# A change to a kernel

A Trainium2 kernel in raw Bass. Each change is traced through the code before it is run; then its result is given, and at the end why.

## The inputs

From the reference program:

~~~python
kernel_name = 'mk_gnn_resnorm_d4_gnn_r8_5e785b'
~~~

The reference program's inputs, by name, type and shape:

~~~text
x: float32 [1024, 512]
src: int32 [32768]
dst: int32 [32768]
L0_gnn_weight: float32 [512, 512]
L0_gnn_bias: float32 [512]
L1_gnn_W1: float32 [512, 512]
L1_gnn_b1: float32 [512]
L1_gnn_W2: float32 [512, 512]
L1_gnn_b2: float32 [512]
L1_gnn_W3: float32 [512, 512]
L1_gnn_b3: float32 [512]
L2_gnn_Wq: float32 [512, 512]
L2_gnn_bq: float32 [512]
L2_gnn_Wk: float32 [512, 512]
L2_gnn_bk: float32 [512]
L2_gnn_Wv: float32 [512, 512]
L2_gnn_bv: float32 [512]
L3_gnn_W1: float32 [512, 512]
L3_gnn_b1: float32 [512]
L3_gnn_W2: float32 [512, 512]
L3_gnn_b2: float32 [512]
~~~

## The kernel

This version passes the check below. Parts that the changes do not touch are left out, as marked.

~~~python
from contextlib import ExitStack
import concourse.bass as bass
from concourse import mybir
ALU = mybir.AluOpType
ACT = mybir.ActivationFunctionType
AX = mybir.AxisListType
F32 = mybir.dt.float32
F32R = mybir.dt.float32r
BF16 = mybir.dt.bfloat16
I32 = mybir.dt.int32
I16 = mybir.dt.int16
U16 = mybir.dt.uint16
P = 128
EPS = 1e-5
NEG = -1000000.0
# ... lines 16 to 18 left out
WIN = 40
BY_DVE = 2
# ... lines 21 to 25 left out
HALF = 4
ZEROED = 5
def gnn_kernel(nc, x, src, dst, w0, b0, w1, b1, w2, b2, w3, b3, wq, bq, wk, bk, wv, bv, v1, c1, v2, c2, out):
    N, D = x.shape
    E = src.shape[0]
    NB = N // P
    FB = D // P
    G = E // (CPG * P)
# ... lines 34 to 36 left out
    SCALE = float(D) ** -0.5
    assert N + 2 * WIN <= APART and NB * APART <= 32768
    assert D == 512 and NB == 2 * HALF and G % BODY == 0 and BODY % SLOTS == 0 and KEYS <= 512 and G <= P
    with ExitStack() as ctx:
# ... lines 41 to 46 left out
        def at(name, start, shape, dt):
            return nc.alloc_sbuf_tensor_at(name, shape, dt, offset=start)
# ... lines 49 to 53 left out
        def sem(name):
            return ctx.enter_context(nc.semaphore(name))
        W = D * FB * 4
        at_adj = region(NB * N * 4)
        adj = at("adj", at_adj, [P, NB, N], F32R)
        hot_lo = at("hot_lo", at_adj, [P, SLOTS * CPG, P], BF16)
        hot_key = at("hot_key", at_adj + SLOTS * CPG * P * 2, [P, SLOTS * CPG, KEYS], BF16)
        count = sb("count", [P, NB, N + WIN], U16)
        xs = sb("xs", [P, NB, D], F32)
        r0 = region(2 * W)
        wfold = at("wfold", r0, [P, FB, D], F32)
        mfold = at("mfold", r0 + W, [P, FB, D], F32)
        y3_lo = at("y3_lo", r0, [P, NB, D], F32R)
        r1 = region(4 * W)
# ... lines 68 to 74 left out
        xt = at("xt", r1 + 2 * W, [P, FB, N], F32)
        y3_hi = at("y3_hi", r1 + 2 * W, [P, NB, D], F32R)
        r2 = region(4 * W)
# ... lines 78 to 84 left out
        w12t = at("w12t", r2 + 3 * W, [P, FB, D], F32)
        ya = (at("ya_hi", r2, [P, NB, D], F32R), at("ya_lo", r2 + 2 * W, [P, NB, D], F32R))
# ... lines 87 to 96 stand in the diff
        bits = at("bits", r3 + 2 * W + 4096, [G, 2, GE], I32)
        key_rows = at("key_rows", r3 + 2 * W + 8192, [G, 3, GE], F32)
# ... lines 99 to 104 left out
        vv = at("vv", r3, [P, NB, D], F32)
        tt = at("tt", r3 + 2 * W, [P, FB, N], F32)
        rest_l3 = at("rest_l3", r3, [P, NB, N], F32R)
# ... lines 108 to 113 stand in the diff
        fold_rows = nc.dram_tensor("fold_rows", [2, D], F32, kind="Internal").ap()
        degrees_kept = nc.dram_tensor("degrees_kept", [1, N], F32, kind="Internal").ap()
        bias0 = sb("bias0", [P, D], F32)
        bias3 = sb("bias3", [P, D], F32)
        biasv = sb("biasv", [P, D], F32)
# ... lines 119 to 123 left out
        ident = sb("ident", [P, P], F32)
# ... lines 125 to 140 left out
        tb = sb("tb", [P, FB], F32)
        gcol = sb("gcol", [P, FB, 2], F32)
        c0 = sb("c0", [P, FB + 1], F32)
        degs = sb("degs", [P, 2, NB], F32)
        degmax = sb("degmax", [P, 2], F32)
        dinv = sb("dinv", [P, 2, NB], F32)
# ... lines 147 to 152 left out
        rr = sb("rr", [P, NB], F32)
        peak = sb("peak", [P, 2, NB], F32)
        esum = sb("esum", [P, 2, NB], F32)
        bank = ctx.enter_context(nc.psum_tensor("bank", [P, 8, 512], F32))
# ... lines 157 to 159 left out
        w_in = {k: sem("w_in_" + k) for k in ("q", "k", "2", "3", "1", "v", "v1", "v2")}
        cols_in, rows_in = sem("cols_in"), sem("rows_in")
# ... lines 162 to 195 left out
        hi_set, lo_set = sem("hi_set"), sem("lo_set")
        hs_done = sem("hs_done")
        act_out, dve_out = sem("act_out"), sem("dve_out")
        var_set, rstd_set = sem("var_set"), sem("rstd_set")
# ... lines 200 to 207 stand in the diff
        probt_set = sem("probt_set")
        mixed = sem("mixed")
        mixed_out = sem("mixed_out")
# ... lines 211 to 249 left out
        def unit_bank(n):
            if n == NU - 1:
                return bank[:, HALF + 3, :]
            return bank[:, n % 4 + (HALF if n <= UA else 0), :]
# ... lines 254 to 267 stand in the diff
        def _(sp):
            sp.dma_start(edge_rows[:, 0, :], dst.rearrange("(g e) -> g e", e=GE)).then_inc(edges_in, 16)
            sp.dma_start(edge_rows[:, 1, :], src.rearrange("(g e) -> g e", e=GE)).then_inc(edges_in, 16)
# ... lines 271 to 290 left out
            sp.wait_ge(fold_kept, 16)
            for n, t in enumerate((fold1, fold2)):
                sp.dma_start(t[:], fold_rows[n, :].partition_broadcast(P)).then_inc(fold_in, 16)
            sp.wait_ge(row_out, 1)
            sp.dma_start(degrees_kept[:], deg_row[0:1, :]).then_inc(deg_kept, 16)
# ... lines 296 to 302 stand in the diff
            for j in range(NB - 1):
                sp.wait_ge(normed, 3 * NB + j + 1)
                sp.dma_start(out[j * P:(j + 1) * P, :], xs[:, j, :]).then_inc(stored, 16)
            for n, cols in enumerate((low_cols, high_cols)):
                sp.wait_ge(normed, 4 * NB + n)
# ... lines 308 to 310 left out
        def _(pool):
            chain = [0]
            def then(ins):
                chain[0] += 1
                ins.then_inc(pool_set, 1)
                pool.wait_ge(pool_set, chain[0])
# ... lines 317 to 332 left out
            for h in range(NB):
                own = slice(h * P, (h + 1) * P)
# ... lines 335 to 338 left out
                nc.gpsimd.tensor_tensor(sym[:, h, own], sym[:, h, own].bitcast(F32), ident[:],
                                        ALU.add).then_inc(sym_set, 1)
            for h in range(NB):
                own = slice(h * P, (h + 1) * P)
                pool.wait_ge(adj_copied, h + 1)
                nc.gpsimd.tensor_tensor(adj[:, h, own], adj[:, h, own].bitcast(F32), ident[:],
# ... lines 345 to 351 stand in the diff
            inverse_roots(0, 1)
            inverse_roots(1, HALF)
            pool.wait_ge(deg_set, 1)
            pool.wait_ge(deg_in, 16)
            nc.gpsimd.tensor_tensor(dinv[:, 1, :], degs[:, 1, :], mhalf[:], ALU.pow).then_inc(dinv_set, 1)
            inverse_roots(HALF, NB)
# ... lines 358 to 374 stand in the diff
                nc.gpsimd.tensor_tensor(xs[:, j, :], xs[:, j, :], biasc2[:], ALU.add).then_inc(biased, 1)
            inverse_roots(3 * NB, 4 * NB)
        @block.tensor
        def _(pe):
            def piece(m):
                n, k = ORDER[m]
                kind, f, h = UNITS[n]
                to = unit_bank(n)
# ... lines 383 to 386 left out
                first, last = k == 0, k == FB - 1
# ... lines 388 to 499 left out
            def rows_step(s, mat, y, lo_from, more=None, before={}):
                for k in range(NB):
# ... lines 502 to 506 left out
                    for b in range(HALF):
# ... lines 508 to 510 left out
                        to = bank[:, HALF * (s % 2) + b, :]
                        for m in [mat] + ([more] if more is not None else []):
                            for part in range(2):
                                mm = pe.matmul(to, m[:, k, j * P:(j + 1) * P], y[part][:, k, :],
                                               start=k == 0 and part == 0 and m is mat,
# ... lines 516 to 540 stand in the diff
                        pe.wait_ge(counted, 1)
# ... lines 542 to 552 stand in the diff
                else:
                    if s == 2 and b == 0:
                        pe.wait_ge(row_out, 1)
                    pe.wait_ge(*freed(s - 2, b))
            def by_cols(g):
                return lambda k, j: g[:, k, j * P:(j + 1) * P]
            def weight_step(s, half, g, w, g_from):
# ... lines 560 to 571 stand in the diff
            def degree_row(mat, first):
                for half in range(2):
# ... lines 574 to 583 left out
            def turn_step(s, half, norms):
                for f in range(FB):
                    bank_free(s, f)
                    for b in range(HALF):
                        j = HALF * half + b
                        pe.wait_ge(normed, norms + j + 1)
                        mm = pe.transpose(bank[:, HALF * (s % 2) + f, b * P:(b + 1) * P],
                                          xs[:, j, f * P:(f + 1) * P], ident[:])
                    mm.then_inc(hs_done, 1)
# ... lines 593 to 618 left out
            def layer1(mats):
                more = mats[1] if len(mats) > 1 else None
# ... lines 621 to 623 left out
                for s, y, lo_from in ((6, ya, 2 * NB), (8, yb, 3 * NB)):
                    for half in range(2):
                        rows_step(s + half, adj, y, lo_from, more)
            with pe.If(big < 1):
# ... lines 628 to 691 stand in the diff
                pe.wait_ge(rest_set, 2)
                layer3([adj, rest_l3])
        @block.scalar
        def _(act):
            def copy_unit(n):
                kind, f, h = UNITS[n]
                at_bank = unit_bank(n)
# ... lines 699 to 783 left out
            def copy_cols(s, half, to, bias=None):
                for f in range(FB):
                    act.wait_ge(hs_done, s * HALF + f + 1)
                    at_bank = bank[:, HALF * (s % 2) + f, :]
                    to_f = to[:, f, half * D:(half + 1) * D]
                    if bias is None:
                        nc.scalar.copy(to_f, at_bank).then_inc(act_out, 1)
                    else:
                        nc.scalar.activation(to_f, at_bank, ACT.Identity, bias=bias[:, f:f + 1]).then_inc(act_out, 1)
            def high(y, k, of):
                nc.scalar.activation(y[0][:, k, :], of, ACT.Copy, scale=dinv[:, 1, k:k + 1]).then_inc(hi_set, 1)
# ... lines 795 to 798 left out
            for half in range(2):
                for f in range(FB):
                    act.wait_ge(hs_done, (2 + half) * HALF + f + 1)
                    nc.scalar.copy(gt1[:, half * HALF:(half + 1) * HALF, f, :],
                                   bank[:, HALF * half + f, :].rearrange("p (b c) -> p b c", c=P)).then_inc(act_out, 1)
            for s, y, rows in ((4, ya, rows_a), (6, yb, rows_b)):
# ... lines 805 to 837 stand in the diff
            chain = [0]
            def then(ins):
                chain[0] += 1
                ins.then_inc(dve_set, 1)
                dve.wait_ge(dve_set, chain[0])
# ... lines 843 to 911 left out
            def low(n, y, of, scale):
                k = n % NB
                dve.wait_ge(hi_set, n + 1)
                V.scalar_tensor_tensor(out=y[1][:, k, :], in0=of, scalar=scale, in1=y[0][:, k, :].bitcast(F32),
                                       op0=ALU.mult, op1=ALU.subtract).then_inc(lo_set, 1)
# ... lines 917 to 920 left out
            for h in range(NB):
                dve.wait_ge(link_turned, h + 1)
                V.scalar_tensor_tensor(out=sym[:, h, :], in0=bank[:, HALF + h % 3, :].bitcast(BF16), scalar=0.0,
                                       in1=link[:, h, :], op0=ALU.add, op1=ALU.max,
                                       accum_out=degs[:, 0, h:h + 1]).then_inc(sym_max, 1)
# ... lines 926 to 929 left out
            dve.wait_ge(rows_in, 16 * 4)
            dve.wait_ge(unit_done, upto["xT"])
# ... lines 932 to 938 stand in the diff
            def added(n, s, of_bias, scale):
                j, b = n % NB, n % HALF
                dve.wait_ge(hs_done, HALF * s + b + 1)
                dve.wait_ge(biased, of_bias + j + 1)
                V.scalar_tensor_tensor(out=xs[:, j, :], in0=bank[:, HALF * (s % 2) + b, :],
                                       scalar=dinv[:, scale, j:j + 1], in1=xs[:, j, :],
                                       op0=ALU.mult, op1=ALU.add).then_inc(dve_out, 1)
            def residual(n, s, of_bias, scale):
                added(n, s, of_bias, scale)
# ... lines 948 to 954 stand in the diff
            def make_rest(rest, turn):
                for h in range(NB):
                    own = slice(h * P, (h + 1) * P)
                    V.tensor_tensor(rest[:, h, :], count[:, h, 0:N], adj[:, h, :].bitcast(F32),
                                    ALU.subtract).then_inc(rest_part, 1)
                    dve.wait_ge(rest_part, turn * NB + h + 1)
                    ins = V.tensor_tensor(rest[:, h, own], rest[:, h, own].bitcast(F32), ident[:], ALU.add)
# ... lines 962 to 968 left out
            then(V.tensor_reduce(degmax[0:1, 0:1], deg_row[0:1, :], AX.X, ALU.max))
            V.tensor_scalar(flags[0:1, 4:5], degmax[0:1, 0:1], float(EXACT), None, ALU.is_gt).then_inc(big_set, 1)
            dve.wait_ge(big_set, 1)
            big = dve.value_load(flags[0:1, 4:5], min_val=0, max_val=1)
            residual(0, 0, 0, 0)
            for j in range(1, HALF):
                residual(j, 0, 0, 0)
                normalise(j - 1)
            with dve.If(big > 0):
                dve.wait_ge(hs_done, 2 * HALF)
                make_rest(rest_l1, 0)
# ... lines 980 to 1000 left out
            for n, y, rows, fold in ((0, ya, rows_a, fold2), (1, yb, rows_b, fold1)):
                for k in range(NB + 1):
                    if k < NB:
                        dve.wait_ge(hs_done, (4 + 2 * n) * HALF + k + 1)
                        V.scalar_tensor_tensor(out=rows[:, k, :], in0=bank[:, k, :],
                                               scalar=dinv[:, 1, k:k + 1], in1=fold[:],
                                               op0=ALU.mult, op1=ALU.add).then_inc(dve_out, 1)
                    if k >= 1:
                        low((2 + n) * NB + k - 1, y, rows[:, k - 1, :], dinv[:, 1, k - 1:k])
            for j in range(NB):
                if j == HALF:
                    normalise(NB + HALF - 1)
                residual(NB + j, 8 + j // HALF, NB, 1)
# ... lines 1014 to 1073 stand in the diff
            def hidden_low(k):
                dve.wait_ge(hi_set, 5 * NB + k + 1)
                then(V.tensor_scalar(hidden[:, k % 4, :], hidden[:, k % 4, :], dinv[:, 1, k:k + 1], 0.0,
                                     ALU.mult, ALU.max))
# ... lines 1078 to 1101 stand in the diff
            V.tensor_scalar(veps[:, j:j + 1], mv[:, j, 1:2], EPS, None, ALU.add).then_inc(var_set, 1)
            dve.wait_ge(rstd_set, 4 * NB)
# ... lines 1104 to 1123 left out
~~~

## The check

Each version is built for the chip and then run in the instruction-level simulator with its race detector on. The run must end, and the outputs must be finite and agree with the reference within bounds. A version can fail by a data race, a semaphore race, a deadlock, NaN or inf, wrong values, a read of memory that it has not written, or a refusal by the build. The simulator fills memory that was never written with NaN and refuses most reads of bytes that still belong to an earlier tile. The race detector takes semaphore waits and drains, with what follows from them, as order. Queue order serves between TensorE's matmuls and transposes, except in the row-tile case below; on another engine it does not order a compute instruction's write after an earlier compute instruction's read, whatever the distance. It also counts as data races, when nothing orders them, two engines on one PSUM bank and 32-partition quadrant, reads included; two matmuls from different row tiles of one tiling mode into one bank and quadrant; and two Pool instructions in which different Q7 cores both read or both write the same 16 partitions, the cores being counted from each operand's start partition. A wait on an engine's compute instruction covers its earlier compute instructions. Most reads of SBUF or PSUM bytes last written under another tensor's name are refused, padding included.

## Change 1, to the kernel above

~~~diff
--- before.py
+++ after.py
@@ -87,10 +87,13 @@
         rows_a = at("rows_a", r2 + 2 * W, [P, NB, D], F32)
         gt1 = at("gt1", r2, [P, NB, FB, P], F32)
         gt3 = at("gt3", r2, [P, FB, N], F32)
-        score = at("score", r2, [P, 2, N], F32)
-        away = at("away", r2 + 2 * N * 4, [P, 2, N], F32)
-        probt = at("probt", r2 + 4 * N * 4, [P, 2, NB, P], F32)
+        score = at("score", r2, [P, 4, N], F32)
+        away = at("away", r2 + 4 * N * 4, [P, 2, N], F32)
         mask = at("mask", r2 + 6 * N * 4, [P, 2, N], BF16)
+        wv_sums = at("wv_sums", r2 + 2 * N * 4, [P, 3, 2, D // 2], F32)
+        m_sums = at("m_sums", r0, [P, 3, 2, D // 2], F32)
+        tt_sums = at("tt_sums", r0, [P, 3, 2, D], F32)
+        xt_sums = at("xt_sums", r1, [P, 3, 2, D], F32)
         r3 = region(4 * W)
         xw = at("xw", r3, [P, NB, D], F32)
         edge_rows = at("edge_rows", r3 + 2 * W, [G, 2, GE], I32)
@@ -108,6 +111,7 @@
         r4 = region(W)
         wv_sb = at("wv_sb", r4, [P, FB, D], F32)
         hidden = at("hidden", r4, [P, 4, D], F32)
+        probt = at("probt", r4, [P, 2, NB, P], F32)
         at_keys = region(2 * CPG * G * 4)
         edge_key = at("edge_key", at_keys, [P, 2, CPG * G], F32)
         grow = at("grow", at_keys, [2, D], F32)
@@ -200,8 +204,10 @@
         normed = sem("normed")
         biased = sem("biased")
         masks_set = sem("masks_set")
-        scored = sem("scored")
-        score_out = sem("score_out")
+        m_summed, wv_summed, xt_summed, tt_summed = sem("m_summed"), sem("wv_summed"), sem("xt_summed"), sem("tt_summed")
+        part_done = sem("part_done")
+        act_parts, dve_parts = sem("act_parts"), sem("dve_parts")
+        rr_set, mix_biased = sem("rr_set"), sem("mix_biased")
         peak_set = sem("peak_set")
         probs_set = sem("probs_set")
         probs_turned = sem("probs_turned")
@@ -254,14 +260,42 @@
         EAGER = NB - 4
         low_cols, high_cols = slice(0, D // 2), slice(D // 2, D)
         y3 = (y3_hi, y3_lo)
-        WHO = "DD" "AA" "DD" "DD" "DD" "ADA" "ADA" "AA" "DD" "AA" "DD"
+        WHO = "DD" "AA" "DD" "DD" "DD" "AA" "AA" "DD" "AA" "DD"
         def freed(s, b):
             who = WHO[s]
             n = HALF * WHO[:s].count(who) + b + 1
             return (act_out if who == "A" else dve_out), n
+        TILES = [h * HALF + i for i in range(HALF) for h in range(2)]
+        def tile_of(n):
+            return TILES[n % NB] if n // NB == 2 else n % NB
+        PARTS = [(of, n, m) for of in "tv" for m in ("M1", "M2") for n in range(2)]
+        PARTS += [(of, n, m) for of in "tv" for m in ("M6", "M7", "M5", "M3", "M4") for n in range(2)]
+        BEFORE_SCORES = len(PARTS)
+        PARTS += [("s", n, m) for m in ("M1", "M2", "M6", "M7", "M5", "M3", "M4") for n in range(2)]
+        PARTS += [("s", n, m) for n in (2, 3) for m in ("M1", "M2", "M6", "M7", "M5", "M3", "M4")]
+        part_at = {part: n + 1 for n, part in enumerate(PARTS)}
+        taken_at, taken = {}, {"A": 0, "D": 0}
+        for part in PARTS:
+            who = "A" if part[2] == "M1" else "D"
+            taken[who] += 2 if part[2] == "M5" else 1
+            taken_at[part] = who, taken[who]
+        def bank_of(part):
+            n = part_at[part] - 1
+            return n % 8 if n < BEFORE_SCORES else n % 4
+        def as_rows(of, at_bank):
+            return at_bank.rearrange("p (i c) -> p i c", i=2) if of == "v" else at_bank
+        def block_of(of, n, name):
+            h, w = int(name[2]) - 1, int(name[1]) - 1
+            if of == "t":
+                return tt[:, 2 * w + n, h * D:(h + 1) * D]
+            if of == "v":
+                return vv[:, HALF * h + 2 * n:HALF * h + 2 * n + 2, w * D // 2:(w + 1) * D // 2]
+            return score[:, 2 * (n % 2) + w, h * D:(h + 1) * D]
+        def left_of(w, sums, h):
+            return {"A11": w[:, 0:2, 0:h], "A12": w[:, 2:4, 0:h], "A22": w[:, 2:4, h:2 * h], "S3": w[:, 0:2, h:2 * h],
+                    "S1": sums[:, 0], "S2": sums[:, 1], "S4": sums[:, 2]}
+        LEFT = {"M1": "A11", "M2": "A12", "M3": "S4", "M4": "A22", "M5": "S1", "M6": "S2", "M7": "S3"}
         block = ctx.enter_context(nc.Block())
-        def turned_at(i):
-            return 0 if i == NB - 2 else HALF
         def wview(w):
             return w.rearrange("(c p) n -> p c n", p=P)
         @block.sync
@@ -296,7 +330,7 @@
             sp.wait_ge(deg_kept, 16)
             sp.dma_start(degs[:, 1, :], degrees_kept[0, :].rearrange("(j p) -> p j", p=P),
                          allow_slow_non_contiguous=True).then_inc(deg_in, 16)
-            sp.wait_ge(hs_done, HALF * 10)
+            sp.wait_ge(part_done, len(PARTS))
             sp.dma_start(v1_sb[:], wview(v1)).then_inc(w_in["v1"], 16)
             sp.dma_start(v2_sb[:], wview(v2)).then_inc(w_in["v2"], 16)
             sp.dma_start(biasc2[:], c2.partition_broadcast(P)).then_inc(rows_in, 16)
@@ -345,7 +379,7 @@
                                         ALU.add).then_inc(adj_set, 1)
             def inverse_roots(first, last):
                 for n in range(first, last):
-                    j = n % NB
+                    j = tile_of(n)
                     pool.wait_ge(var_set, n + 1)
                     nc.gpsimd.tensor_tensor(rstd[:, j:j + 1], veps[:, j:j + 1], mhalf[:, j:j + 1],
                                             ALU.pow).then_inc(rstd_set, 1)
@@ -358,17 +392,39 @@
             for j in range(NB):
                 pool.wait_ge(lo_set, NB + j + 1)
                 nc.gpsimd.tensor_tensor(xs[:, j, :], xs[:, j, :], bias3[:], ALU.add).then_inc(biased, 1)
+            def left_sums(w, sums, done):
+                h = D // 2
+                then(nc.gpsimd.tensor_tensor(sums[:, 0], w[:, 0:2, h:D], w[:, 2:4, h:D], ALU.add))
+                then(nc.gpsimd.tensor_tensor(sums[:, 1], sums[:, 0], w[:, 0:2, 0:h], ALU.subtract))
+                nc.gpsimd.tensor_tensor(w[:, 0:2, h:D], w[:, 0:2, 0:h], w[:, 0:2, h:D], ALU.subtract)
+                nc.gpsimd.tensor_tensor(sums[:, 2], w[:, 2:4, 0:h], sums[:, 1], ALU.subtract).then_inc(done, 1)
+            pool.wait_ge(hs_done, HALF * 6)
+            left_sums(mfold, m_sums, m_summed)
+            pool.wait_ge(hs_done, HALF * 8)
+            pool.wait_ge(w_in["v"], 16)
+            left_sums(wv_sb, wv_sums, wv_summed)
             inverse_roots(NB, 2 * NB)
+            def masks(m):
+                if m >= 2:
+                    pool.wait_ge(peak_set, m - 1)
+                then(nc.gpsimd.tensor_scalar(mask[:, m % 2, :], count[:, TILES[m], 0:N], 1.0, None, ALU.min))
+                nc.gpsimd.tensor_scalar(away[:, m % 2, :], mask[:, m % 2, :], -1.0, -NEG,
+                                        ALU.add, ALU.mult).then_inc(masks_set, 1)
             pool.wait_ge(*freed(10, 0))
-            for i in range(NB):
-                if i >= 2:
-                    pool.wait_ge(peak_set, i - 1)
-                then(nc.gpsimd.tensor_scalar(mask[:, i % 2, :], count[:, i, 0:N], 1.0, None, ALU.min))
-                nc.gpsimd.tensor_scalar(away[:, i % 2, :], mask[:, i % 2, :], -1.0, -NEG,
-                                        ALU.add, ALU.mult).then_inc(masks_set, 1)
-                if i >= 2:
-                    inverse_roots(2 * NB + i - 2, 2 * NB + i - 1)
-            inverse_roots(3 * NB - 2, 3 * NB)
+            masks(0)
+            masks(1)
+            pool.wait_ge(hs_done, HALF * 12)
+            pool.wait_ge(rows_in, 16 * 4)
+            for m in range(NB):
+                j = TILES[m]
+                pool.wait_ge(rr_set, j + 1)
+                nc.gpsimd.tensor_tensor(xs[:, j, :], xs[:, j, :], biasv[:], ALU.add).then_inc(mix_biased, 1)
+            for m in range(2, 6):
+                masks(m)
+            inverse_roots(2 * NB, 2 * NB + 3)
+            masks(6)
+            masks(7)
+            inverse_roots(2 * NB + 3, 3 * NB)
             pool.wait_ge(rows_in, 16 * 5)
             for j in range(NB):
                 pool.wait_ge(lo_set, 4 * NB + j + 1)
@@ -516,25 +572,29 @@
                                                stop=k == NB - 1 and part == 1 and (more is None or m is more))
                         if k == NB - 1:
                             mm.then_inc(hs_done, 1)
-            def cols_part(s, ks, mat, y, lo_from, more=None):
+            def cols_part(s, ks, mat, y, lo_from, more, order):
                 half = slice((s % 2) * D, (s % 2 + 1) * D)
-                for k in ks:
-                    pe.wait_ge(lo_set, lo_from + k + 1)
+                for n in ks:
+                    k = order[n]
+                    pe.wait_ge(lo_set, lo_from + n + 1)
                     for f in range(FB):
-                        if k == 0:
+                        if n == 0:
                             bank_free(s, f)
                         to = bank[:, HALF * (s % 2) + f, :]
                         for m in [mat] + ([more] if more is not None else []):
                             for part in range(2):
                                 mm = pe.matmul(to, y[part][:, k, f * P:(f + 1) * P], m[:, k, half],
-                                               start=k == 0 and part == 0 and m is mat,
-                                               stop=k == NB - 1 and part == 1 and (more is None or m is more))
-                        if k == NB - 1:
+                                               start=n == 0 and part == 0 and m is mat,
+                                               stop=n == NB - 1 and part == 1 and (more is None or m is more))
+                        if n == NB - 1:
                             mm.then_inc(hs_done, 1)
-            def cols_steps(s, mat, y, lo_from, more=None):
+            def cols_steps(s, mat, y, lo_from, more=None, order=range(NB)):
                 for ks in (range(HALF), range(HALF, NB)):
                     for half in range(2):
-                        cols_part(s + half, ks, mat, y, lo_from, more)
+                        cols_part(s + half, ks, mat, y, lo_from, more, order)
+            def part_taken(part):
+                who, n = taken_at[part]
+                pe.wait_ge(act_parts if who == "A" else dve_parts, n)
             def bank_free(s, b):
                 if s == 0:
                     if b == 0:
@@ -542,11 +602,11 @@
                 elif s == 1:
                     if b == 2:
                         pe.wait_ge(row_out, 1)
-                elif s == 16:
+                elif s == 12:
                     if b == 0:
-                        pe.wait_ge(score_out, NB)
-                        pe.wait_ge(probt_set, NB - 1)
-                elif s == 17:
+                        for part in PARTS[-HALF:]:
+                            part_taken(part)
+                elif s == 13:
                     if b == 0:
                         pe.wait_ge(probt_set, NB)
                         pe.wait_ge(mixed_out, NB)
@@ -560,12 +620,12 @@
                 for b in range(HALF):
                     bank_free(s, b)
                     j = HALF * half + b
-                    for cols in (low_cols, high_cols) if (s, b) == (23, HALF - 1) else (slice(0, D),):
+                    for cols in (low_cols, high_cols) if (s, b) == (19, HALF - 1) else (slice(0, D),):
                         for k in range(FB):
                             if b == 0:
                                 pe.wait_ge(*freed(g_from, k))
                             if cols is high_cols:
-                                pe.wait_ge(*freed(22, 0))
+                                pe.wait_ge(*freed(18, 0))
                             mm = pe.matmul(bank[:, 0 if cols is high_cols else HALF * (s % 2) + b, cols],
                                            g(k, j), w[:, k, cols], start=k == 0, stop=k == FB - 1)
                         mm.then_inc(hs_done, 1)
@@ -628,64 +688,96 @@
                 layer1([adj])
             with pe.Else():
                 layer1([adj, rest_l1])
-            pe.wait_ge(w_in["v"], 16)
-            for half in range(2):
-                s = 10 + 3 * half
-                turn_step(s, half, NB)
-                weight_step(s + 1, half, by_cols(xt), wv_sb, s)
-                for f in range(FB):
-                    bank_free(s + 2, f)
-                    for k in range(FB):
-                        mm = pe.matmul(bank[:, HALF * (s % 2) + f, :], mfold[:, k, f * P:(f + 1) * P],
-                                       xt[:, k, half * D:(half + 1) * D], start=k == 0, stop=k == FB - 1)
-                    mm.then_inc(hs_done, 1)
-            def scores(i):
-                pe.wait_ge(*freed(12 if i < HALF else 15, 3))
-                if i >= 2:
-                    pe.wait_ge(score_out, i - 1)
-                for c in range(2):
-                    if i < 2:
-                        pe.wait_ge(*freed(14, 2 * i + c))
-                    for k in range(FB):
-                        mm = pe.matmul(bank[:, 2 * (i % 2) + c, :], tt[:, k, i * P:(i + 1) * P],
-                                       xt[:, k, c * D:(c + 1) * D], start=k == 0, stop=k == FB - 1)
-                mm.then_inc(scored, 1)
-            def turn_probs(i):
-                pe.wait_ge(probs_set, i + 1)
-                pe.wait_ge(*(freed(15, 1) if i == 0 else (score_out, i + 1) if i == NB - 2
-                             else (probt_set, min(i, NB - 2))))
+            right = {"M1": xt[:, 0:2, 0:D], "M2": xt[:, 2:4, 0:D], "M3": xt[:, 2:4, D:N], "M7": xt[:, 0:2, D:N],
+                     "M5": xt_sums[:, 0], "M6": xt_sums[:, 1], "M4": xt_sums[:, 2]}
+            right_at = {"M5": 1, "M6": 2, "M7": 3, "M4": 4}
+            lefts = {"t": left_of(mfold, m_sums, D // 2), "v": left_of(wv_sb, wv_sums, D // 2),
+                     "s": left_of(tt, tt_sums, D)}
+            def part(of, n, m):
+                at = part_at[of, n, m] - 1
+                to = bank[:, bank_of((of, n, m)), :]
+                a, b = lefts[of][LEFT[m]], right[m]
+                if of == "t" and m == "M1" and n == 0:
+                    pe.wait_ge(m_summed, 1)
+                if of == "v" and m == "M1" and n == 0:
+                    pe.wait_ge(wv_summed, 1)
+                if at < HALF:
+                    pe.wait_ge(*freed(10, max(at, 1 if m == "M1" else 3)))
+                elif at < 2 * HALF:
+                    pe.wait_ge(*freed(11, at - HALF))
+                else:
+                    part_taken(PARTS[at - (8 if at < BEFORE_SCORES else HALF)])
+                if of != "s" and m in right_at:
+                    pe.wait_ge(xt_summed, right_at[m])
+                if of == "s" and m == "M1":
+                    pe.wait_ge(dve_parts, taken_at["t", 1, "M2"][1])
+                elif of == "s" and m == "M2":
+                    pe.wait_ge(dve_parts, taken_at["t", 1, "M4"][1])
+                elif of == "s":
+                    pe.wait_ge(tt_summed, 1)
+                if of == "v":
+                    for i in range(2):
+                        rows = slice((2 * n + i) * P, (2 * n + i + 1) * P)
+                        for k in range(2):
+                            mm = pe.matmul(to[:, i * D // 2:(i + 1) * D // 2], b[:, k, rows], a[:, k, :],
+                                           start=k == 0, stop=k == 1)
+                else:
+                    for k in range(2):
+                        mm = pe.matmul(to, a[:, k, n * P:(n + 1) * P], b[:, k, :], start=k == 0, stop=k == 1)
+                mm.then_inc(part_done, 1)
+            def turn_probs(m):
+                pe.wait_ge(probs_set, m + 1)
+                if m == 0:
+                    for part in PARTS[BEFORE_SCORES - HALF - 4:BEFORE_SCORES - HALF]:
+                        part_taken(part)
+                else:
+                    pe.wait_ge(probt_set, m)
                 for j in range(NB):
-                    mm = pe.transpose(bank[:, turned_at(i) + j // 4, (j % 4) * P:(j % 4 + 1) * P],
-                                      score[:, i % 2, j * P:(j + 1) * P], ident[:])
+                    mm = pe.transpose(bank[:, HALF + j // 4, (j % 4) * P:(j % 4 + 1) * P],
+                                      score[:, m % 4, j * P:(j + 1) * P], ident[:])
                 mm.then_inc(probs_turned, 1)
-            def mix(i):
-                pe.wait_ge(probt_set, i + 1)
-                pe.wait_ge(*(freed(15, 2 + i) if i < 2 else (mixed_out, i - 1)))
-                if i == 0:
-                    pe.wait_ge(*freed(14, 3))
+            def mix(m):
+                pe.wait_ge(probt_set, m + 1)
+                if m == 0:
+                    part_taken(PARTS[BEFORE_SCORES - 1])
+                if m >= 2:
+                    pe.wait_ge(mixed_out, m - 1)
                 for j in range(NB):
-                    mm = pe.matmul(bank[:, 6 + i % 2, :], probt[:, i % 2, j, :], vv[:, j, :],
+                    mm = pe.matmul(bank[:, 6 + m % 2, :], probt[:, m % 2, j, :], vv[:, j, :],
                                    start=j == 0, stop=j == NB - 1)
                 mm.then_inc(mixed, 1)
-            pe.wait_ge(*freed(13, 3))
-            scores(0)
-            scores(1)
-            for i in range(NB - 2):
-                turn_probs(i)
-                scores(i + 2)
-                if i == NB - 3:
-                    turn_probs(NB - 2)
-                mix(i)
-            turn_probs(NB - 1)
-            mix(NB - 2)
-            mix(NB - 1)
+            turn_step(10, 0, NB)
+            for n in range(4):
+                part(*PARTS[n])
+            turn_step(11, 1, NB)
+            for n in range(4, part_at["s", 1, "M4"]):
+                part(*PARTS[n])
+            turn_probs(0)
+            mix(0)
+            turn_probs(1)
+            for n in (2, 3):
+                part("s", n, "M1")
+                part("s", n, "M2")
+                mix(2 * n - 3)
+                part("s", n, "M6")
+                part("s", n, "M7")
+                turn_probs(2 * n - 2)
+                part("s", n, "M5")
+                mix(2 * n - 2)
+                part("s", n, "M3")
+                part("s", n, "M4")
+                turn_probs(2 * n - 1)
+            mix(5)
+            for m in (6, 7):
+                turn_probs(m)
+                mix(m)
             def layer3(mats):
                 more = mats[1] if len(mats) > 1 else None
                 for n, w in enumerate((v1_sb, v2_sb)):
-                    cols_steps(16 + 4 * n, adj, y3, (4 + n) * NB, more)
+                    cols_steps(12 + 4 * n, adj, y3, (4 + n) * NB, more, TILES if n == 0 else range(NB))
                     pe.wait_ge(w_in["v1" if n == 0 else "v2"], 16)
                     for half in range(2):
-                        weight_step(18 + 4 * n + half, half, by_cols(gt3), w, 16 + 4 * n + half)
+                        weight_step(14 + 4 * n + half, half, by_cols(gt3), w, 12 + 4 * n + half)
             with pe.If(big < 1):
                 layer3([adj])
             with pe.Else():
@@ -805,33 +897,59 @@
                 for k in range(NB):
                     act.wait_ge(*freed(s + k // HALF, k % HALF))
                     high(y, k, rows[:, k, :])
-            for half in range(2):
-                copy_cols(10 + 3 * half, half, xt)
-                copy_cols(12 + 3 * half, half, tt, tb)
-            for i in range(NB):
-                act.wait_ge(peak_set, i + 1)
-                nc.scalar.activation(score[:, i % 2, :], score[:, i % 2, :], ACT.Exp, bias=peak[:, 1, i:i + 1],
-                                     accum_out=esum[:, 0, i:i + 1]).then_inc(probs_set, 1)
-                if i == NB - 1:
-                    for k in range(EAGER):
-                        act.wait_ge(normed, 2 * NB + k + 1)
-                        high(y3, k, xs[:, k, :])
-                act.wait_ge(probs_turned, i + 1)
-                if i >= 2:
-                    act.wait_ge(mixed, i - 1)
-                nc.scalar.copy(probt[:, i % 2, :, :].rearrange("p j q -> p (j q)"),
-                               bank[:, turned_at(i):turned_at(i) + 2, :].rearrange("p a b -> p (a b)")).then_inc(probt_set, 1)
-            for k in range(EAGER, NB):
-                act.wait_ge(normed, 2 * NB + k + 1)
-                high(y3, k, xs[:, k, :])
+            def first_part(of, n):
+                act.wait_ge(part_done, part_at[of, n, "M1"])
+                if of == "s" and n >= 2:
+                    act.wait_ge(probs_turned, 2 * n - 3)
+                nc.scalar.copy(block_of(of, n, "C12"), as_rows(of, bank[:, bank_of((of, n, "M1")), :])).then_inc(act_parts, 1)
+            def exponents(m):
+                act.wait_ge(peak_set, m + 1)
+                t = TILES[m]
+                nc.scalar.activation(score[:, m % 4, :], score[:, m % 4, :], ACT.Exp, bias=peak[:, 1, t:t + 1],
+                                     accum_out=esum[:, 0, t:t + 1]).then_inc(probs_set, 1)
+            def copy_probs(m):
+                act.wait_ge(probs_turned, m + 1)
+                if m >= 2:
+                    act.wait_ge(mixed, m - 1)
+                nc.scalar.copy(probt[:, m % 2, :, :].rearrange("p j q -> p (j q)"),
+                               bank[:, HALF:HALF + 2, :].rearrange("p a b -> p (a b)")).then_inc(probt_set, 1)
+            def high3(m):
+                act.wait_ge(normed, 2 * NB + m + 1)
+                high(y3, TILES[m], xs[:, TILES[m], :])
+            copy_cols(10, 0, xt)
+            first_part("t", 0)
+            first_part("t", 1)
+            copy_cols(11, 1, xt)
+            first_part("v", 0)
+            first_part("v", 1)
+            first_part("s", 0)
+            first_part("s", 1)
+            exponents(0)
+            exponents(1)
+            copy_probs(0)
+            exponents(2)
+            copy_probs(1)
+            for n in (2, 3):
+                first_part("s", n)
+                exponents(2 * n - 1)
+                copy_probs(2 * n - 2)
+                copy_probs(2 * n - 1)
+                exponents(2 * n)
+            copy_probs(6)
+            exponents(7)
+            for m in range(EAGER):
+                high3(m)
+            copy_probs(7)
+            for m in range(EAGER, NB):
+                high3(m)
+            copy_cols(12, 0, gt3)
+            copy_cols(13, 1, gt3)
+            for k in range(NB):
+                act.wait_ge(*freed(14 + k // HALF, k % HALF))
+                nc.scalar.activation(y3[0][:, k, :], hidden[:, k % 4, :], ACT.Relu,
+                                     scale=dinv[:, 1, k:k + 1]).then_inc(hi_set, 1)
             copy_cols(16, 0, gt3)
             copy_cols(17, 1, gt3)
-            for k in range(NB):
-                act.wait_ge(*freed(18 + k // HALF, k % HALF))
-                nc.scalar.activation(y3[0][:, k, :], hidden[:, k % 4, :], ACT.Relu,
-                                     scale=dinv[:, 1, k:k + 1]).then_inc(hi_set, 1)
-            copy_cols(20, 0, gt3)
-            copy_cols(21, 1, gt3)
         @block.vector
         def _(dve):
             V = nc.vector
@@ -932,7 +1050,7 @@
             for j in range(NB):
                 V.tensor_tensor(xs[:, j, :], xs[:, j, :], bias0[:], ALU.add).then_inc(biased, 1)
             def moments(n):
-                j = n % NB
+                j = tile_of(n)
                 then(V.bn_stats(stats[:], xs[:, j, :]))
                 then(V.bn_aggr(mv[:, j, :], stats[:]))
                 V.tensor_scalar(veps[:, j:j + 1], mv[:, j, 1:2], EPS, None, ALU.add).then_inc(var_set, 1)
@@ -948,7 +1066,7 @@
                 dve.wait_ge(*freed(s, n % HALF))
                 moments(n)
             def normalise(n):
-                j = n % NB
+                j = tile_of(n)
                 dve.wait_ge(rstd_set, n + 1)
                 V.tensor_scalar(xs[:, j, :], xs[:, j, :], mv[:, j, 0:1], rstd[:, j:j + 1],
                                 ALU.subtract, ALU.mult).then_inc(normed, 1)
@@ -1014,60 +1132,129 @@
                 if j % HALF:
                     normalise(NB + j - 1)
             normalise(2 * NB - 1)
-            V.tensor_reduce(c0[:, FB:FB + 1], c0[:, 0:FB], AX.X, ALU.add)
-            for half in range(2):
-                s = 11 + 3 * half
-                for b in range(HALF):
-                    j = HALF * half + b
+            def add_part(of, n, m, to, own, f=None):
+                dve.wait_ge(part_done, part_at[of, n, m])
+                at_bank = as_rows(of, bank[:, bank_of((of, n, m)), :])
+                to, own = block_of(of, n, to), block_of(of, n, own)
+                if f is not None and of == "t":
+                    ins = V.scalar_tensor_tensor(out=to, in0=at_bank, scalar=tb[:, f + n:f + n + 1], in1=own,
+                                                 op0=ALU.add, op1=ALU.add)
+                else:
+                    ins = V.tensor_tensor(to, at_bank, own, ALU.add)
+                ins.then_inc(dve_parts, 1)
+            def own_done(of, n, m, more=0):
+                dve.wait_ge(dve_parts, taken_at[of, n, m][1] + more)
+            def m2(of, n):
+                who, count_ = taken_at[of, n, "M1"]
+                dve.wait_ge(act_parts, count_)
+                add_part(of, n, "M2", "C11", "C12", 0)
+            def m6(of, n):
+                add_part(of, n, "M6", "C12", "C12")
+            def m7(of, n):
+                if of == "s" and n >= 2:
+                    dve.wait_ge(probs_turned, 2 * n - 2)
+                own_done(of, n, "M6")
+                add_part(of, n, "M7", "C21", "C12", 2)
+            def m5(of, n):
+                own_done(of, n, "M7")
+                add_part(of, n, "M5", "C22", "C21")
+                add_part(of, n, "M5", "C12", "C12")
+            def m3(of, n):
+                own_done(of, n, "M5")
+                add_part(of, n, "M3", "C12", "C12", 0)
+            def m4(of, n):
+                add_part(of, n, "M4", "C21", "C21")
+            def row_terms(first, last):
+                for j in range(first, last):
                     dve.wait_ge(normed, NB + j + 1)
                     then(V.tensor_tensor_reduce(out=fold2[:], in0=xs[:, j, :], in1=urow[:], scale=1.0, scalar=0.0,
                                                 op0=ALU.mult, op1=ALU.add, accum_out=rr[:, j:j + 1]))
-                    V.tensor_scalar(rr[:, j:j + 1], rr[:, j:j + 1], c0[:, FB:FB + 1], None, ALU.add)
-                for b in range(HALF):
-                    j = HALF * half + b
-                    dve.wait_ge(hs_done, HALF * s + b + 1)
-                    V.tensor_tensor(vv[:, j, :], bank[:, HALF * (s % 2) + b, :], biasv[:], ALU.add).then_inc(dve_out, 1)
-            dve.wait_ge(dve_out, freed(14, 3)[1])
-            def mask_scores(i):
-                dve.wait_ge(scored, i + 1)
-                dve.wait_ge(masks_set, i + 1)
-                if i >= 2:
-                    dve.wait_ge(probs_turned, i - 1)
-                V.scalar_tensor_tensor(out=score[:, i % 2, :],
-                                       in0=bank[:, 2 * (i % 2):2 * (i % 2) + 2, :].rearrange("p a b -> p (a b)"),
-                                       scalar=rr[:, i:i + 1], in1=mask[:, i % 2, :],
-                                       op0=ALU.add, op1=ALU.mult).then_inc(score_out, 1)
-                dve.wait_ge(score_out, i + 1)
-                then(V.tensor_tensor_reduce(out=score[:, i % 2, :], in0=score[:, i % 2, :], in1=away[:, i % 2, :],
+                    V.tensor_scalar(rr[:, j:j + 1], rr[:, j:j + 1], c0[:, FB:FB + 1], None, ALU.add).then_inc(rr_set, 1)
+            V.tensor_reduce(c0[:, FB:FB + 1], c0[:, 0:FB], AX.X, ALU.add)
+            row_terms(0, HALF)
+            m2("t", 0)
+            m2("t", 1)
+            dve.wait_ge(*freed(11, 1))
+            V.tensor_tensor(xt_sums[:, 0], xt[:, 0:2, D:N], xt[:, 0:2, 0:D], ALU.subtract).then_inc(xt_summed, 1)
+            dve.wait_ge(*freed(11, 3))
+            dve.wait_ge(xt_summed, 1)
+            V.tensor_tensor(xt_sums[:, 1], xt[:, 2:4, D:N], xt_sums[:, 0], ALU.subtract).then_inc(xt_summed, 1)
+            V.tensor_tensor(xt[:, 0:2, D:N], xt[:, 2:4, D:N], xt[:, 0:2, D:N], ALU.subtract).then_inc(xt_summed, 1)
+            dve.wait_ge(xt_summed, 2)
+            V.tensor_tensor(xt_sums[:, 2], xt[:, 2:4, 0:D], xt_sums[:, 1], ALU.subtract).then_inc(xt_summed, 1)
+            m2("v", 0)
+            m2("v", 1)
+            for step in (m6, m7, m5, m3, m4):
+                step("t", 0)
+                step("t", 1)
+                if step is not m6:
+                    t = HALF + (m7, m5, m3, m4).index(step)
+                    row_terms(t, t + 1)
+            own_done("t", 1, "M4")
+            then(V.tensor_tensor(tt_sums[:, 0], tt[:, 0:2, D:N], tt[:, 2:4, D:N], ALU.add))
+            then(V.tensor_tensor(tt_sums[:, 1], tt_sums[:, 0], tt[:, 0:2, 0:D], ALU.subtract))
+            V.tensor_tensor(tt[:, 0:2, D:N], tt[:, 0:2, 0:D], tt[:, 0:2, D:N], ALU.subtract)
+            V.tensor_tensor(tt_sums[:, 2], tt[:, 2:4, 0:D], tt_sums[:, 1], ALU.subtract).then_inc(tt_summed, 1)
+            for step in (m6, m7, m5, m3, m4):
+                step("v", 0)
+                step("v", 1)
+            def mask_scores(m):
+                t, n, row = TILES[m], m // 2, score[:, m % 4, :]
+                own_done("s", n, "M4" if m % 2 else "M3")
+                dve.wait_ge(masks_set, m + 1)
+                then(V.scalar_tensor_tensor(out=row, in0=row, scalar=rr[:, t:t + 1], in1=mask[:, m % 2, :],
+                                            op0=ALU.add, op1=ALU.mult))
+                then(V.tensor_tensor_reduce(out=row, in0=row, in1=away[:, m % 2, :],
                                             scale=1.0, scalar=-3.0e38, op0=ALU.add, op1=ALU.max,
-                                            accum_out=peak[:, 0, i:i + 1]))
-                V.tensor_scalar(peak[:, 1, i:i + 1], peak[:, 0, i:i + 1], -1.0, None, ALU.mult).then_inc(peak_set, 1)
-            def attended(i):
-                dve.wait_ge(mixed, i + 1)
-                dve.wait_ge(probs_set, i + 1)
-                then(V.reciprocal(esum[:, 1, i:i + 1], esum[:, 0, i:i + 1]))
-                V.scalar_tensor_tensor(out=xs[:, i, :], in0=bank[:, 6 + i % 2, :], scalar=esum[:, 1, i:i + 1],
-                                       in1=xs[:, i, :], op0=ALU.mult, op1=ALU.add).then_inc(mixed_out, 1)
-                dve.wait_ge(mixed_out, i + 1)
-                moments(2 * NB + i)
-            def low3(k):
-                low(4 * NB + k, y3, xs[:, k, :], dinv[:, 1, k:k + 1])
-            mask_scores(0)
-            mask_scores(1)
-            for i in range(NB):
-                if i + 2 < NB:
-                    mask_scores(i + 2)
-                if i == NB - 3:
-                    for k in range(EAGER):
-                        low3(k)
-                if i >= NB - 2:
-                    low3(i - 2)
-                attended(i)
-                if i >= 1:
-                    normalise(2 * NB + i - 1)
-            normalise(3 * NB - 1)
-            for k in range(NB - 2, NB):
-                low3(k)
+                                            accum_out=peak[:, 0, t:t + 1]))
+                V.tensor_scalar(peak[:, 1, t:t + 1], peak[:, 0, t:t + 1], -1.0, None, ALU.mult).then_inc(peak_set, 1)
+            def attended(m):
+                t = TILES[m]
+                dve.wait_ge(mixed, m + 1)
+                dve.wait_ge(probs_set, m + 1)
+                dve.wait_ge(mix_biased, m + 1)
+                then(V.reciprocal(esum[:, 1, t:t + 1], esum[:, 0, t:t + 1]))
+                V.scalar_tensor_tensor(out=xs[:, t, :], in0=bank[:, 6 + m % 2, :], scalar=esum[:, 1, t:t + 1],
+                                       in1=xs[:, t, :], op0=ALU.mult, op1=ALU.add).then_inc(mixed_out, 1)
+                dve.wait_ge(mixed_out, m + 1)
+                moments(2 * NB + m)
+            def low3(m):
+                t = TILES[m]
+                dve.wait_ge(hi_set, 4 * NB + m + 1)
+                V.scalar_tensor_tensor(out=y3[1][:, t, :], in0=xs[:, t, :], scalar=dinv[:, 1, t:t + 1],
+                                       in1=y3[0][:, t, :].bitcast(F32), op0=ALU.mult, op1=ALU.subtract).then_inc(lo_set, 1)
+            for step in (m2, m6, m7, m5, m3, m4):
+                step("s", 0)
+                step("s", 1)
+            for m in range(4):
+                mask_scores(m)
+            attended(0)
+            for n in (2, 3):
+                m2("s", n)
+                attended(2 * n - 3)
+                normalise(2 * NB + 2 * n - 4)
+                m6("s", n)
+                m7("s", n)
+                m5("s", n)
+                attended(2 * n - 2)
+                normalise(2 * NB + 2 * n - 3)
+                m3("s", n)
+                m4("s", n)
+                mask_scores(2 * n)
+                mask_scores(2 * n + 1)
+            normalise(2 * NB + 4)
+            attended(5)
+            normalise(2 * NB + 5)
+            for m in range(EAGER):
+                low3(m)
+            attended(6)
+            normalise(2 * NB + 6)
+            for m in (4, 5):
+                low3(m)
+            attended(7)
+            normalise(2 * NB + 7)
+            for m in (6, 7):
+                low3(m)
             with dve.If(big > 0):
                 dve.wait_ge(mixed, NB)
                 make_rest(rest_l3, 1)
@@ -1078,24 +1265,24 @@
                 V.tensor_tensor(y3[1][:, k, :], hidden[:, k % 4, :], y3[0][:, k, :].bitcast(F32),
                                 ALU.subtract).then_inc(lo_set, 1)
             for k in range(NB):
-                dve.wait_ge(hs_done, 18 * HALF + k + 1)
+                dve.wait_ge(hs_done, 14 * HALF + k + 1)
                 V.scalar_tensor_tensor(out=hidden[:, k % 4, :], in0=bank[:, k, :], scalar=dinv[:, 1, k:k + 1],
                                        in1=biasc1[:], op0=ALU.mult, op1=ALU.add).then_inc(dve_out, 1)
                 if k >= 1:
                     hidden_low(k - 1)
             hidden_low(NB - 1)
             for j in range(NB - 1):
-                residual(3 * NB + j, 22 + j // HALF, 2 * NB, 1)
+                residual(3 * NB + j, 18 + j // HALF, 2 * NB, 1)
                 if j >= 1:
                     normalise(3 * NB + j - 1)
             normalise(4 * NB - 2)
             j = NB - 1
             dve.wait_ge(biased, 3 * NB)
             for n, cols in enumerate((low_cols, high_cols)):
-                dve.wait_ge(hs_done, 24 * HALF + n)
+                dve.wait_ge(hs_done, 20 * HALF + n)
                 V.scalar_tensor_tensor(out=xs[:, j, cols], in0=bank[:, (NB - 1, 0)[n], cols], scalar=dinv[:, 1, j:j + 1],
                                        in1=xs[:, j, cols], op0=ALU.mult, op1=ALU.add).then_inc(dve_out, 1)
-                dve.wait_ge(dve_out, freed(23, HALF - 1)[1] + n)
+                dve.wait_ge(dve_out, freed(19, HALF - 1)[1] + n)
                 ins = V.bn_stats(stats2[:, n, :], xs[:, j, cols])
             then(ins)
             then(V.bn_aggr(mv[:, j, :], stats2[:].rearrange("p n s -> p (n s)")))
~~~

### Trace

1. Hunks in order.
 - Layout: `score` grows to 4 slots (r2+0..4N*4), `away` moves to r2+4N*4, `probt` moves to r4. New: `wv_sums` at r2+2N*4, `m_sums` and `tt_sums` at r0, `xt_sums` at r1.
 - Semaphores: `scored` and `score_out` go; `m_summed`, `wv_summed`, `xt_summed`, `tt_summed`, `part_done`, `act_parts`, `dve_parts`, `rr_set`, `mix_biased` arrive.
 - `WHO`, `TILES`, `PARTS`, `taken_at`, `bank_of`, block helpers (Winograd products).
 - SP: the v1/v2 load waits on `part_done`.
 - Pool: `tile_of`, `left_sums`, `masks`, biasv adds.
 - PE: `cols_part` order, `bank_free` 12/13, parts, `turn_probs`, `mix`.
 - ACT and DVE: matching copies and adds; steps renumbered by -4.

2. Sizes: D=512, FB=4, NB=8, N=1024. W=D*FB*4=8192 B. `score` takes 16384 B, `away` r2+16384..24576, `mask` r2+24576..28672. `wv_sums` is 3*2*256*4=6144 B at r2+8192..14336. `m_sums` is 6144 B at r0. `tt_sums` and `xt_sums` are 12288 B each, inside 16384. `probt` is 2*8*128*4=8192=W, which fits r4. Total space is unchanged apart from aliasing.

3. WHO check. Old steps: 0-1 DD, 2-3 AA, 4-9 DDDDDD, 10-15 ADAADA, 16-17 AA, 18-19 DD, 20-21 AA, 22-23 DD. New: "DD","AA","DD","DD","DD" gives 0-9, "AA" 10-11, "AA" 12-13, "DD" 14-15, "AA" 16-17, "DD" 18-19. The printed string is DD AA DD DD DD AA AA DD AA DD, 20 letters. `copy_cols(10,0,xt)`, `copy_cols(11,1,xt)`, `copy_cols(12..13)`, `copy_cols(16..17)` all match A. Final waits `hs_done 20*HALF+n`: 19 full steps plus 3 tiles plus two halves give 80 and 81. That agrees.

4. Algebra. Strassen-Winograd with A as left transposed: A11=w[:,0:2,0:h] (K-first half, M-first half). A12 in C=AB has K second, M first: w[:,2:4,0:h], correct. A21 = w[:,0:2,h:], A22 = w[:,2:4,h:]. S1=A21+A22, S2=S1-A11, S3=A11-A21 (written onto A21), S4=A12-S2. Code: sums0=A21+A22; sums1=S1-A11; in place A11-A21; sums2=A12-S2. Correct. B: T1=B12-B11, T2=B22-T1, T3=B22-B12, T4=T2-B21 in the standard form. B21=xt[:,2:4,0:D], B12=xt[:,0:2,D:N]. Code: `xt_sums[2] = xt[:,2:4,0:D] - xt_sums[1]` = B21-T2, the opposite sign, so M4=A22(B21-T2) is added. Products: M1=A11B11, M2=A12B21, M3=S4B22, M4=A22·, M5=S1T1, M6=S2T2, M7=S3T3. C11=M1+M2; U2=M1+M6; U3=U2+M7; C21=U3-M4std; C22=U3+M5; C12=U2+M5+M3. These match the adds.

5. Roles for "v": v = x·Wv, rows are x tokens. The code puts xt as stationary, wv as moving, with result block (xt half, w half). C = A^T-form with w as left: C_{w-half,x-half}, transposed. `block_of`: h=int(name[2])-1 token half, w feature half; vv[:, 4h+2n.., w*256..]. Rows of `b` are (2n+i)*P in 0..511. Correct. For "t": tt[:,2w+n, hD..]: m columns n*P:(n+1)*P within 256. Correct. For "s": a width is 512, n is 0..3, and C row half w: tile 4w+n; score slot 2(n%2)+w. TILES=[0,4,1,5,2,6,3,7]; m=2n+w gives tile 4w+n, slot m%4. Consistent.

6. Bias. t: M2 on C11 adds tb[:,f+n], f=0; M7 to C21 f=2, giving tb[2+n]; C22 is derived from C21, which already holds it; M3 adds f=0 to C12. All four covered. M5 on C22: U3+bias+M5, correct.

7. V bias. biasv is added by Pool onto xs rather than vv. Softmax weights sum to one after `esum`, so adding biasv once is equal. `masks` rows with zero neighbours still give weights summing to 1. This must follow uses of xs: turn steps (`hs_done >= 48` covers step 11) and `rr_set j+1` after the second DVE op. `rr_set` increments on the tensor_scalar, which follows a completed `then`. Closed.

8. PARTS counts. t,v × M1,M2 × 2 = 8; then 20; BEFORE_SCORES=28. s: 14 + 14, total 56. Banks 0-27 %8; scores 28.. %4: 28%4=0. First four parts t M1 n0,n1, M2 n0,n1 use banks 0-3; v use 4-7. Step 10 uses banks 0-3, step 11 banks 4-7. PE: parts 0-3 wait `freed(10, max(at,1))`, M2 waits freed(10,3). M1 reads xt[:,0:2,0:D] and writes bank 0/1: freed(10,1). Good. v parts 4-7 wait freed(11,at-4); their data come from the step 10 half, already awaited.

9. Score-phase bank wait: at≥28 waits on PARTS[at-4]. For at=28 (bank 0), PARTS[24] had bank 24%8=0. 24..27 have banks 0-3. Good. Banks 4,5 for `turn_probs(0)`: PARTS[20:24] have banks 4-7, taken. BEFORE_SCORES-HALF-4=20. Closed. `mix(0)` awaits PARTS[27], so all v adds are finished; its ACT part is covered since DVE's M2 waited for `act_parts`. M2's C11 write is also earlier. Closed.

10. taken counts. M5 counts 2; `taken_at` for M5 is the second add. DVE order must follow PARTS: t M2×2, v M2×2, t steps, v steps, s steps n 0,1, then n=2: m2,m6,m7,m5,m3,m4. Agrees. D counts: t M2 1,2; v 3,4; t M6 5,6; M7 7,8; M5 10,12; M3 13,14; M4 15,16.
 `m5` for n=0: `own_done("M7")` waits 7; C22 reads C21; C12 reads the M6 result, waited earlier by M7. `m3` waits M5's second. `m4` writes C21 after M5 read it (DVE write after own read); m3's wait of `own_done M5` covers the read. Within M5 for interleaved n both hold. M7 writes C21 after M6's wait.

11. Xt in-place: `xt[:,0:2,D:N] = ...` overwrites B12. Readers: `xt_sums[:,0]`, waited with `xt_summed 1`. PE reading xt second half before? Parts M1, M2 read only 0:D. `dve.wait_ge(*freed(11,1))` then (11,3). Fine. M3 reads xt[:,2:4,D:N], covered by earlier DVE waits (M6's wait 2). xt_sums is at r1: rest_l1 lives there in layer 1; its last readers are step 8/9 matmuls. DVE waited freed(11,1) through PE order. Names are written before read.

12. `m_sums` at r0: overlaps wfold (0..8192 at r0), mfold at r0+W=8192..16384. m_sums is 6144, no overlap with mfold. Pool waits `hs_done 24`, i.e. steps 0-5. Is r0 otherwise used? `y3_lo` spans later. rest_l1 placement is omitted. Weight-use of wfold: steps 4 and 5 presumably, as `rows_a` scaled from steps 4-5. Closed by that wait as far as printed. `tt_sums` at r0 takes 12288 B, overlapping mfold 8192..12288: DVE writes after `own_done("t",1,"M4")`, and M4 reads mfold; earlier t parts precede it in PE order. The wait value 16 comes after `part_done` of t M4. Closed.

13. y3_lo at r0 (16384 B): `low3(0)` runs after `attended(5)` and after all M4 s n=3 parts done, so `tt_sums` reads end. y3_hi at r1+2W is the space of xt: ACT's `high3(0)` is after exponents(7) → peak_set 8 → all parts done. Closed.

14. `wv_sums` at r2+8192..14336 in `rows_a`/`ya`: ya_hi r2..r2+16384 is read by layer-1 step 6/7; the Pool wait `hs_done HALF*8`=32 covers steps 0-7. gt1 at r2 is used in steps 2-5. gt3 later. rows_a is at r2+16384, untouched. score slots 2,3 span r2+8192..16384: ACT's first_part("s",0) writes C12 → slot 2(0)+0=0 (h=1,w=0); n=1 C12 slot 2, at r2+8192. Does that overwrite wv_sums after v's reads? `first_part("s",1)` waits `part_done` of s n=1 M1, later than all v parts. Slots 1,3 likewise. Closed.

15. `wv_sb` in r4 modified in place after `w_in["v"]`. probt over wv_sb: copy_probs(0) waits `probs_turned`, later than the v parts. `hidden` over probt is written after step 14 matmuls, later than mixes. The name order is sound.

16. `away` at r2+16384..24576 and mask in r2+24576 overlap rows_a (r2+16384..32768) and ya_lo. Pool waits freed(10,0): ACT's copy of step 10, whose transpose needs `normed NB+j`, hence step 8/9 matmuls and rows_a's readers on DVE/ACT before. Pool masks reuse at m: waits peak_set m-1, covering slot m%2. Good.

17. Pool deadlock: `masks(5)` needs peak_set 4, from mask_scores(3), before `attended(0)`, good. `inverse_roots(16,19)` needs var_set 19: attended(0),(1),(2). DVE then m3,m4, mask_scores(4),(5): masks 4,5 issued already. masks(6) waits peak_set 5; var 19 comes before peak 5. DVE n=2: normalise(16) after attended(1): rstd_set 17 from Pool, good; normalise(17) fine. n=3: m2, attended(3), normalise(18) ok (rstd 19), ..., attended(4), normalise(19): needs rstd_set 20, issued by Pool only after masks(6), masks(7). masks(7) waits peak_set 6 = mask_scores(5), done in n=2. Good. masks(7) passes, then roots proceed. `mask_scores(6)` fine.

18. PE/ACT cycle for n=2: PE after mix(0), turn_probs(1): part s2 M1 waits PARTS[at-4]. at=42: PARTS[38] = s M3 n0. Fine. mix(1) waits probt_set 2, ACT copy_probs(1), preceded by exponents(2), peak 3. fine. s2 M1 ACT waits probs_turned 1; DVE m2 writes C11 slot 0 plus reads C12. C12 slot 0 (turned 1). M7 writes slot 1, waits probs_turned 2. Turn_probs(2) waits probs_set 3, probt_set 2. mix(2) needs probt 3: ACT after first_part(2), exponents(3), copy_probs(2). mixed_out 1 done. PE turn_probs(3) waits probs_set 4 ok and probt_set 3. PE s2 M5 before mix(2) waits PARTS[42+4-4]=M1 of s2, act_parts. M3 needs M2 taken. M5 taken by DVE before attended(2). DVE attended(1) waits mixed 2: PE's mix(1) comes after M1,M2. Fine. n=3: M1 of s3 at=49 waits PARTS[45]=s2 M7; ACT waits probs_turned 3. copy_probs(3) waits probs_turned 4; then exponents(4) peak 5. mix(3) waits probt 4, mixed_out 2. turn_probs(4) ok. M7 s3 DVE waits probs_turned 4. exponents(5): peak 6. copy_probs(4), mix(4) mixed_out 3. copy_probs(5) waits turned 6: PE turn_probs(5) after M4; M4 (at=55) waits PARTS[51]=s3 M6, taken. M3 (54) waits M2. exponents(6) waits peak 7: after DVE attended(4). Fine. No cycle.

19. Slot safety of score for n=3: slots 2,3; slot 2 = m2 turned (3), slot 3 = m3 turned (4). ok. Block C12 w=0 slot 2. C22 w=1 slot 3 written in M5 after M7. Good.

20. Bank collisions: ACT copy of part bank versus DVE: distinct. bank 4-5 probt: ACT reads while PE waits `probt_set m`. `bank_free(12,0)` waits last four parts (banks 0-3). Parts 52-55 cover M7,M5,M3,M4. `bank_free(13)`: probt_set 8, mixed_out 8.
 v part banks: two start groups in one bank (columns 0-255, 256-511), sequential; the second `start=True` clears bits but the first group is complete. Fine.

21. PE dtypes: parts multiply F32 operands, plain as before. Left slices `a[:,k,n*P..]` are legal. For v, output 256 columns. Layer 3 order: y3 k=TILES[n], lo_set 4NB+n+1; low3 order m. The `m[:,k,half]` uses k. Pool's bias loop `lo_set, 4*NB+j+1` then modifies xs[:,j,:] with j natural, whereas lo_set now follows TILES. For j=1: lo_set 34 means tiles 0 and 4 were read by low3, but tile 1 is the third. Preceding Pool instructions: `inverse_roots` waits var_set only. `rows_in 16*5` waits for biasc2, issued after all `part_done` (56) and a DMA. Nothing orders the biasc2 add on xs tile 1 with low3(2)'s read or high3(2)'s. At lo_set=34, low3(1) done, low3(2) reads xs[:,1,:] just next on DVE, while Pool writes xs[:,1,:].
 Could the printed hunk alter this? The loop line `pool.wait_ge(lo_set, 4 * NB + j + 1)` is unchanged context, adding into `xs[:, j, :]`. Does rstd order help? inverse_roots ends after var_set 24, issued after attended(7), and Pool's in-order stream reaches the loop only then. By then DVE has completed low3(0..5): lo_set ≥ 38 before var_set 24 (`attended(7)` follows low3(4),(5)). Tiles read: 0,4,1,5,2,6. Remaining: m=6 tile 3, m=7 tile 7. Loop j=3 waits lo_set 36, already met, yet low3(6) reads tile 3 after normalise(23).

22. So at j=3, Pool adds biasc2 to xs[:,3,:] once `lo_set` ≥36. normalise(22) on tile 3 came before attended(7), but high3(6) and low3(6) read tile 3. low3(6) follows normalise(23), which waits rstd_set 24, Pool's instruction before the loop. Pool then does j=0,1,2 and reaches j=3 with no wait on low3(6) (lo_set 39). Unordered: DVE read and Pool write on xs[:,3,:], a race.

23. Forecast: an order-tracking detector sees low3(6) against Pool's j=3 add as unordered regardless of timing. high3(6) on ACT has the same gap. j=7 waits 40, fine. No earlier fault was found; a data race is forecast first.

Verdict before the run: it fails with a data race (chance of passing: 10 in 100).

### Result

The version failed with a data race.

~~~text
RaceCondition: Single-core race (core 0)
WRITE(xs_53) without proper synchronization with prior op READ(xs_53) which is Activation instruction #330, but this WRITE is only synchronized with Activation instructions through #329.
Prior Instruction I-5840 : ACT Activation wait:S[normed]>=23 out=[dt.float32r@y3_hi_65_set+1536:[[4096, 128], [1, 512]]] in=[dt.float32@xs_53_set+1536:[[4096, 128], [1, 512]], 0, dt.float32@dinv_134_set+11:[[16, 128], [1, 1]], 0] func=ActivationFunctionType.Copy  update:S[hi_set]++1
Current Instruction I-416 :  PL TensorTensor wait:S[lo_set]>=36 out=[dt.float32@xs_53_set+1536:[[4096, 128], [1, 512]]] in=[dt.float32@xs_53_set+1536:[[4096, 128], [1, 512]], dt.float32@bias0_105_set:[[512, 128], [1, 512]]] op=AluOpType.add  update:S[biased]++1
~~~

## Trying a fix

Step 22 found it. Pool I-416, waiting `lo_set` 36, is the j=3 add on `xs`; ACT #330, waiting `normed` 23, is `high3(6)` on `TILES[6]`=3. A repair can wait for that tile's `low3`, count 39, while keeping natural order for `residual`'s `biased` counts.

~~~diff
--- before.py
+++ after.py
@@ -428,5 +428,5 @@
             pool.wait_ge(rows_in, 16 * 5)
             for j in range(NB):
-                pool.wait_ge(lo_set, 4 * NB + j + 1)
+                pool.wait_ge(lo_set, 4 * NB + TILES.index(j) + 1)
                 nc.gpsimd.tensor_tensor(xs[:, j, :], xs[:, j, :], biasc2[:], ALU.add).then_inc(biased, 1)
             inverse_roots(3 * NB, 4 * NB)
~~~

Tile j is read by `high3` and then `low3` at position `TILES.index(j)`, so the new count covers both: 39 for j=3 and 40 for j=7. Neither `low3` nor `high3` waits for this Pool loop, so no cycle appears, and `biased` keeps its order. The smaller counts at j=4 to 6 follow the wait for 39. The remaining risk is a fault in later layer 3 code or a left-out alias that the stop hid. Chance of passing: 85 in 100.

The patched version passed the check.

The run confirms that the wait for tile j's position in `TILES` removes the race, and it showed no second fault; the patched version was not run on a chip. The patch cures the fault: Pool now waits for `high3(6)` and `low3(6)` before it writes tile 3. The adds on tiles 4 to 6, whose own counts are at most 38, still stand behind the wait for 39.

## Why change 1 failed

The rule comes from the code and the message: a count orders only the tiles that its producers have handled. Before the change, `low3(k)` and the high copies ran in natural order, so the same wait covered tile j. The Trainium skill's architecture page calls unsynchronised access by independent engines a real hazard, so a chip could be harmed too, though its timing was not run.

The trace in hindsight. Steps 21 to 23 decided it. Step 23 adds that `high3(6)` on ACT "has the same gap"; the message names that one.

Step 21 is false where it says "Nothing orders the biasc2 add on xs tile 1 with low3(2)'s read or high3(2)'s". Pool had already waited for `var_set` 24, which follows low3(5), and low3(2) follows its own wait on `hi_set` 35, so both reads are ordered; the same step then reaches 38.

The reuse of r0 in step 12 and of `gt1` in step 14 leaned on left-out lines. The patched version keeps those layouts, and the simulator raised nothing there.

To carry over. When a change permutes the order in which a producer handles tiles, check every wait that turns its count back into a tile index, on unchanged lines too, and then the waits on any count that its consumer raises.
